# A change to a kernel

A Trainium2 kernel in raw Bass. Each change is traced through the code before it is run; then its result is given, and at the end why.

## The inputs

The reference program's inputs, by name, type and shape:

~~~text
x: float32 [16, 112, 256]
ctx_1024: float32 [16, 375, 256]
fside_BxSxS2_0: float32 [16, 112, 375]
mask_BxSxS2_ik1: int32 [16, 112, 375]
g_xattn: float32 [1]
g_ffn: float32 [1]
L0_xattn_wq_k: float32 [256, 256]
L0_xattn_wq_b: float32 [256]
L0_xattn_wk_k: float32 [256, 256]
L0_xattn_wk_b: float32 [256]
L0_xattn_wv_k: float32 [256, 256]
L0_xattn_wv_b: float32 [256]
L0_xattn_wo_k: float32 [256, 256]
L0_xattn_wo_b: float32 [256]
L0_ffn_norm_weight: float32 [256]
L0_ffn_router_w: float32 [8, 256]
L0_ffn_sw1: float32 [256, 1024]
L0_ffn_sb1: float32 [1024]
L0_ffn_sw2: float32 [1024, 256]
L0_ffn_sb2: float32 [256]
L0_ffn_ew1: float32 [8, 256, 1024]
L0_ffn_eb1: float32 [8, 1024]
L0_ffn_ew2: float32 [8, 1024, 256]
L0_ffn_eb2: float32 [8, 256]
~~~

## The kernel

This version passes the check below. Parts that the changes do not touch are left out, as marked.

~~~python
from contextlib import ExitStack
import concourse.bass as bass
from concourse import mybir
F32, F16, I32 = mybir.dt.float32, mybir.dt.float16, mybir.dt.int32
ALU = mybir.AluOpType
ACT = mybir.ActivationFunctionType
AX = mybir.AxisListType
P = 128
B, S, D = 16, 112, 256
S2, H = 375, 16
DH = D // H
T = B * S
NT = T // P
NTP = 8
KC = 3
KP = S2 // KC
ND = D // P
E, F = 8, 1024
NF = F // P
TILE = 256
ST = T // TILE
RT = (2 * T + E * (TILE - 1)) // TILE
ZT = -(-(RT + 2) // (B - 2))
ROWS = ZT * (B - 2) * TILE
YROWS = (E + B - 2) * TILE
assert YROWS >= RT * TILE and ROWS >= (RT + 2) * TILE
SMALLS = 9
ZEROS = (ZT + 1) * (B - 2)
QB = 4
QC = B // QB
Q_TILES = [range(-(-c * QB * S // P), -(-(c + 1) * QB * S // P)) for c in range(QC)]
W_ORDER = (1, 0, 2, 3)
HI, LO = 0, 1
PASSES = ((HI, HI), (HI, LO), (LO, HI))
ORDER = [h + d for h in range(0, H, 4) for d in (0, 2, 1, 3)]
SLOT = 64
STACK = 3 * DH
Q_PARTS, K_PARTS = (HI, LO, HI), (HI, HI, LO)
BACK = 4
LN_EPS, RMS_EPS = 1e-5, 1e-8
BIG = 3.0e38
def flamingo_block(nc, x, ctx, gp, mask, g_xattn, g_ffn, wq, bq, wk, bk, wv, bv, wo, bo, nw, router,
                   sw1, sb1, sw2, sb2, ew1, eb1, ew2, eb2, out):
    x_rows = x.rearrange("b s d -> (b s) d")
    out_rows = out.rearrange("b s d -> (b s) d")
    k_scratch = nc.dram_tensor("k_scratch", (B, H, STACK, S2), F16, kind="Internal").ap()
    q_scratch = nc.dram_tensor("q_scratch", (H, STACK, T), F16, kind="Internal").ap()
    x_sent = nc.dram_tensor("x_sent", (ROWS, 2 * D), F16, kind="Internal").ap()
    y_sent = nc.dram_tensor("y_sent", (YROWS, D), F32, kind="Internal").ap()
    with ExitStack() as st:
        def sb(name, shape, dt):
            return st.enter_context(nc.sbuf_tensor(name, shape, dt))
        def sem(name):
            return st.enter_context(nc.semaphore(name))
        x_sb = sb("x_sb", [P, NT, D], F32)
        xnT = sb("xnT", [P, 2, ND, T], F16)
        oT = xnT
        x2T = xnT
        qT = sb("qT", [P, 2, ND, T], F16)
        xpair = qT[:, :, :, :].rearrange("p a b t -> p (a b t)").rearrange("p (i c) -> p i c", i=NT)
        arena = sb("arena", [P, H // 2 * T // 2], F32)
        q_stack = arena[:, :].bitcast(F16).rearrange("p (j t) -> p j t", j=H // 2)
        hid32 = arena[:, 0:NF * TILE].rearrange("p (f n) -> p f n", f=NF)
        hid = arena[:, NF * TILE:2 * NF * TILE].bitcast(F16).rearrange("p (a f n) -> p a f n", a=2, f=NF)
        back = arena[:, 0:BACK * 2 * D].rearrange("p (a c d) -> p a c d", a=BACK, c=2)
        xn2 = arena[:, 0:NT * D].rearrange("p (i d) -> p i d", i=NT)
        qb = sb("qb", [P, 2, H // 2, S], F16)
        kst_all = sb("kst", [P, H * S2], F16)
# ... lines 69 to 91 left out
        nw_bc = sb("nw_bc", [P, D], F32)
# ... lines 93 to 103 left out
        mv = sb("mv", [P, NT, 2], F32)
        nrm = sb("nrm", [P, 8, NT], F32)
        rt = sb("rt", [P, 6, NT, E], F32)
        order = sb("order", [P, E], F32)
        before = sb("before", [P, 2, NTP + NT, E], F32)
        top = sb("top", [P, 10, NT], F32)
        count16 = sb("count16", [P, 3, NT, E], F16)
        est = sb("est", [P, 6, E + E], F32)
        est_i = sb("est_i", [P, 2, E], I32)
        tile_of = sb("tile_of", [P, E + 2], I32)
        slots = sb("slots", [P, 2, NT], I32)
        w1s = sb("w1s", [P, ND, F], F32)
        w2s = sb("w2s", [P, NF, D], F32)
        wstage = w2s[:, :, :].rearrange("p (n c) d -> p n c d", n=4)
# ... lines 118 to 120 left out
        PAD = 2 * DH
        values_pad = [w[0:KP, 1].rearrange("p a n c -> p (a n c)").bitcast(F32)[:, 0:KC * (H + 1) * PAD].rearrange(
            "p (c n) -> p c n", c=KC) for w in (w1, w2)]
        xn = w1[:, 0].rearrange("p a c f -> p (a c f)").bitcast(F32).rearrange("p (i d) -> p i d", d=D)
        NX = 2 * ND * F // 2 // D
        xin = sb("xin", [P, TILE // P, 2 * D], F16)
        xT = sb("xT", [P, 2 * ND, TILE], F16)
        y_sb = sb("y_sb", [P, TILE // P, D], F32)
        zero = y_sb[:, :, :].rearrange("p a d -> p (a d)").bitcast(F16)
        ps = st.enter_context(nc.psum_tensor("ps", [P, 8, 512], F32))
        SC, PT, OB, PR = (0, 1), (2, 3), (4, 5), (6, 7)
        in_x, in_w = [sem(f"in_x{n}") for n in range(2)], [sem(f"in_wa{n}") for n in range(4)]
# ... lines 133 to 136 left out
        consts = sem("consts")
# ... lines 138 to 152 left out
        o_read, rr_made, rT_mm, rT_made = sem("o_read"), sem("rr_made"), sem("rT_mm"), sem("rT_made")
        ri_made, oT_hi, oT_lo = sem("ri_made"), sem("oT_hi"), sem("oT_lo")
        pj_mm, x2_made = sem("pj_mm"), sem("x2_made")
        n2a, n2_made, n2_hi, n2_lo = sem("n2a"), sem("n2_made"), sem("n2_hi"), sem("n2_lo")
        n2_T, n2_Ts, rl_mm = sem("n2_T"), sem("n2_Ts"), sem("rl_mm")
        z_done = sem("z_done")
        gap_zero, pad_zero, sent_zero, sum_zero = sem("gap_zero"), sem("pad_zero"), sem("sent_zero"), sem("sum_zero")
        cnt_made, rank_mm, slot_made, tiles_made, scattered = (
            sem("cnt_made"), sem("rank_mm"), sem("slot_made"), sem("tiles_made"), sem("scattered"))
# ... lines 162 to 164 left out
        x_in = sem("x_in")
        xT_mm, xT_made = sem("xT_mm"), sem("xT_made")
        h_mm, h_relu, h_hi, h_split = sem("h_mm"), sem("h_relu"), sem("h_hi"), sem("h_split")
        y_mm, y_made, y_out = sem("y_mm"), sem("y_made"), sem("y_out")
        back_in = [sem(f"back_in{p}") for p in range(BACK)]
        mixed, out_done = sem("mixed"), sem("out_done")
        block = st.enter_context(nc.Block())
        SC_FREE, PROBS_FREE, PT_FREE, AT_FREE, O_FREE, Y_FREE = 2, 4, 2, 2, 2, 16
        def bank(n, rows, cols):
            return ps[0:rows, n, 0:cols]
        def turned_ctx(k):
            return ps[:, PR[k], 0:KC * P].bitcast(F16).rearrange("p (a c n) -> p a c n", a=2, c=KC)
        def turned_sums(p):
            return ps[:, OB[p], 256:256 + ND * S].rearrange("p (c q) -> p c q", c=ND)
        @block.sync
        def _(sp):
            half = NT // 2
            w_of = (wq, wk, wv, wo)
            def load_x(n):
                rows = slice(n * half * P, (n + 1) * half * P)
                sp.dma_start(x_sb[:, n * half:(n + 1) * half], x_rows[rows].rearrange("(i p) d -> p i d", p=P)).then_inc(in_x[n], 16)
            def load_attention_weights(n):
                sp.dma_start(wstage[:, n], w_of[n].rearrange("(c p) n -> p c n", p=P)).then_inc(in_w[n], 16)
            def load_context(b, p):
                sp.dma_start(ctx_in[:, p], ctx[bass.ds(b, 1)].rearrange("a (c p) d -> p (a c) d", p=KP)).then_inc(in_ctx[p], 16)
            def load_sides(b, p):
                sp.dma_start(mask_in[:, p], mask[bass.ds(b, 1)].rearrange("a q k -> q (a k)")).then_inc(in_mask[p], 16)
                sp.dma_start(gp_in[:, p], gp[bass.ds(b, 1)].rearrange("a q k -> q (a k)")).then_inc(in_gp[p], 16)
# ... lines 193 to 228 left out
            def load_weights(e):
                if e > 0:
                    sp.wait_ge(w1_lo, e + 1)
                sp.dma_start(w1s[:, :, :], ew1[e].rearrange("(c p) f -> p c f", p=P)).then_inc(in_w1, 16)
                if e > 0:
                    sp.wait_ge(w2_lo, e + 1)
                sp.dma_start(w2s[:, :, :], ew2[e].rearrange("(c p) d -> p c d", p=P)).then_inc(in_w2, 16)
            restack_keys(0, 0)
            sp.wait_ge(gap_zero, 1)
            def restack_queries(c):
                cols = slice(c * QB * S, (c + 1) * QB * S)
                sp.wait_ge(q_hi, ND * (c + 1))
                sp.wait_ge(q_lo, ND * (c + 1))
                for m in range(ND):
                    for n, a in enumerate(Q_PARTS):
                        sp.dma_start(q_scratch[m * H // ND:(m + 1) * H // ND, n * DH:(n + 1) * DH, cols], qT[:, a, m, cols]).then_inc(q_out, 16)
                sp.wait_ge(q_out, 96 * (c + 1))
                for par in range(2):
                    sp.dma_start(q_stack[par * SLOT:par * SLOT + STACK, :, cols],
                                 q_scratch[:, :, cols].rearrange("(j e) r t -> e r j t", e=2)[par]).then_inc(q_in[c], 16)
            restack_queries(0)
            sp.wait_ge(sent_zero, 1)
            def send_zeros(t):
                for k in range(ZT):
                    sp.dma_start(x_sent[bass.ds((t * ZT + k) * TILE, TILE)].rearrange("(a p) c -> p a c", p=P),
                                 zero.rearrange("p (a c) -> p a c", a=2)).then_inc(z_done, 16)
                sp.dma_start(y_sent[bass.ds((t + E) * TILE, TILE)].rearrange("(a p) d -> p a d", p=P), y_sb[:, :, :]).then_inc(z_done, 16)
            def step(t, p, more):
                if more:
                    turned, next_t = sp.compute_val(7 * t + 5), sp.compute_val(t + 1)
                    sp.wait_ge(in_x[0], 16)
                    sp.wait_ge(prep_mm, turned)
                    sp.wait_ge(ctx_lo, next_t)
                    sp.wait_ge(neg_made, next_t)
                    load_context(t + 2, p)
                    load_sides(t + 2, p)
                restack_keys(t + 1, 1 - p)
                if isinstance(t, int) and t + 1 < QC:
                    restack_queries(t + 1)
                if isinstance(t, int) and t + 1 == QC:
                    sp.wait_ge(small_T, 2)
                    sp.dma_start(w1s[:, :, :], sw1.rearrange("(c p) f -> p c f", p=P)).then_inc(in_w1, 16)
                    sp.wait_ge(w_lo, 4)
                    sp.dma_start(w2s[:, :, :], sw2.rearrange("(c p) d -> p c d", p=P)).then_inc(in_w2, 16)
                if more:
                    send_zeros(t)
# ... lines 275 to 283 left out
            load_weights(0)
            sp.wait_ge(av_made, H // 2 * B + AT_FREE)
            sp.dma_start(b2_bc, eb2.partition_broadcast(P)).then_inc(in_b2, 16)
            def load_tile(r):
                sp.dma_start(xin[:, :, :], x_sent[bass.ds(r * TILE, TILE)].rearrange("(a p) c -> p a c", p=P)).then_inc(x_in, 16)
            def store_tile(r):
                sp.wait_ge(xT_mm, r + 2)
                load_tile(r + 2)
                sp.wait_ge(y_made, 2 * r + 2 * ST + 4)
                sp.dma_start(y_sent[bass.ds(r * TILE, TILE)].rearrange("(a p) c -> p a c", p=P), y_sb[:, :, :]).then_inc(y_out, 16)
            load_weights(1)
            sp.wait_ge(scattered, 16 * 2 * NT)
            load_tile(0)
            sp.wait_ge(xT_mm, 1)
            load_tile(1)
            sp.wait_ge(tiles_made, 1)
            for e in range(E):
                first = sp.value_load(tile_of[0:1, e:e + 1], min_val=e, max_val=RT)
                end = sp.value_load(tile_of[0:1, e + 1:e + 2], min_val=e + 1, max_val=RT)
                if e + 2 < E:
                    load_weights(e + 2)
                with sp.Fori(first, end) as r:
                    store_tile(r)
            for i in range(NT):
                sp.wait_ge(mixed, i + 1)
                sp.dma_start(out_rows[i * P:(i + 1) * P], x_sb[:, i]).then_inc(out_done, 16)
            sp.wait_ge(out_done, 16 * NT)
        @block.gpsimd
        def _(pool):
            pool.memset(ident[:, :], 0.0).then_inc(consts, 1)
            pool.wait_ge(consts, 1)
            pool.affine_select(out=ident[:, :], in_=ident[:, :], compare_op=ALU.not_equal, fill=1.0,
                               base=0, pattern=[[-1, P]], channel_multiplier=1).then_inc(consts, 1)
            pool.wait_ge(consts, 2)
            pool.tensor_copy(ident16[:, :], ident[:, :]).then_inc(consts, 1)
            pool.memset(ones16[:, :], 1.0).then_inc(consts, 1)
            pool.wait_ge(consts, 4)
            pool.memset(arena[32:64, :], 0.0).then_inc(gap_zero, 1)
            pool.wait_ge(gap_zero, 1)
            def make_neg(b, p, n):
                loaded = pool.compute_val(16 * n)
                pool.wait_ge(consts, 4)
                pool.wait_ge(in_mask[p], loaded)
                pool.tensor_scalar(neg[:, p], mask_in[:, p], 1.0e9, -1.0e9, ALU.mult, ALU.add).then_inc(neg_made, 1)
            def take_queries(b, p):
                rows = slice(0, SLOT + STACK)
                pool.tensor_copy(qb[rows, p], q_stack[rows, :, bass.ds(b * S, S)]).then_inc(qb_made, 1)
            def split_context(b, p, n, turned):
                loaded = pool.compute_val(16 * n)
                now = pool.compute_val(b + 1)
                pool.wait_ge(consts, 4)
                pool.wait_ge(in_ctx[p], loaded)
                if turned is not None:
                    pool.wait_ge(prep_mm, turned)
                pool.tensor_copy(ctx_pair[:, HI], ctx_in[:, p]).then_inc(ctx_hi, 1)
                pool.wait_ge(consts, 4)
                pool.wait_ge(ctx_hi, now)
                pool.tensor_tensor(ctx_pair[:, LO], ctx_in[:, p], ctx_pair[:, HI], ALU.subtract).then_inc(ctx_lo, 1)
# ... lines 342 to 351 left out
            take_queries(1, 1)
            pool.memset(tri[:, :], 0.0).then_inc(consts, 1)
            pool.wait_ge(consts, 5)
            pool.affine_select(out=tri[:, :], in_=tri[:, :], compare_op=ALU.is_ge, fill=1.0,
                               base=0, pattern=[[-1, P]], channel_multiplier=1).then_inc(consts, 1)
            for e in range(E):
                pool.memset(order[:, e:e + 1], float(E - e)).then_inc(sum_zero, 1)
            pool.memset(before[:, :, :, :], 0.0).then_inc(sum_zero, 1)
            pool.memset(est[:, :, :], 0.0).then_inc(sum_zero, 1)
            def step(t, p, n):
                turned = pool.compute_val(7 * t + 9)
                split_context(t + 2, p, n, turned)
                done = pool.compute_val(16 * t + 16 + SC_FREE)
                pool.wait_ge(consts, 4)
                pool.wait_ge(sc_read, done)
                make_neg(t + 2, p, n)
                take_queries(t + 2, p)
# ... lines 369 to 380 left out
            pool.tensor_copy(w2[:, 0, HI], w2s[:, :, :]).then_inc(w2_hi, 1)
            def split_low(n, p):
                pool.wait_ge(w1_hi, n + 1)
                pool.tensor_tensor(w1[:, p, LO], w1s[:, :, :], w1[:, p, HI], ALU.subtract).then_inc(w1_lo, 1)
                pool.wait_ge(w2_hi, n + 1)
                pool.tensor_tensor(w2[:, p, LO], w2s[:, :, :], w2[:, p, HI], ALU.subtract).then_inc(w2_lo, 1)
            split_low(0, 0)
            pool.wait_ge(bo_made, 1)
            pool.wait_ge(xn_made, NT)
            pool.tensor_tensor(x_sb[:, :, :], x_sb[:, :, :], bo_bc[:, :].unsqueeze(1).to_broadcast([P, NT, D]), ALU.add).then_inc(resid, 1)
            for i in range(NT):
                pool.wait_ge(n2_made, i + 1)
                pool.wait_ge(n2_hi, i + 1)
                pool.tensor_tensor(xpair[:, i, D:2 * D], xn2[:, i], xpair[:, i, 0:D], ALU.subtract).then_inc(n2_lo, 1)
            split_low(1, 1)
            pool.wait_ge(n2_lo, NT)
            pool.wait_ge(slot_made, 1)
            pool.wait_ge(z_done, 16 * ZEROS)
            for i in range(NT):
                for j in range(2):
                    pool.indirect_dma_start(x_sent[:, :], bass.IndirectOffsetOnAxis(ap=slots[:, j, i:i + 1], axis=0),
                                            xpair[:, i], None).then_inc(scattered, 16)
            for n in range(2, E + 1):
                split_low(n, n % 2)
            pool.wait_ge(tiles_made, 1)
            last = pool.value_load(tile_of[0:1, E:E + 1], min_val=E, max_val=RT)
            stored = pool.compute_val(last * 16 + Y_FREE)
            pool.wait_ge(slot_made, 1)
            pool.wait_ge(y_out, stored)
            for i in range(NT):
                if i >= BACK:
                    pool.wait_ge(mixed, i - BACK + 1)
                for j in range(2):
                    pool.indirect_dma_start(back[:, i % BACK, j], None, y_sent[:, :],
                                            bass.IndirectOffsetOnAxis(ap=slots[:, j, i:i + 1], axis=0)
                                            ).then_inc(back_in[i % BACK], 16)
        @block.scalar
        def _(act):
            def weights_high(n):
                act.wait_ge(in_w[n], 16)
                act.activation(wpair[:, n, HI], wstage[:, n], ACT.Copy, scale=0.25 if n == 0 else 1.0).then_inc(w_hi, 1)
            def turned_high(tiles):
                for i in tiles:
                    act.wait_ge(xn_T, i + 1)
                    act.activation(xnT[:, HI, :, i * P:(i + 1) * P], bank(i % 4, P, D).rearrange("p (c t) -> p c t", c=ND),
                                   ACT.Copy).then_inc(xn_hi, 1)
            def queries_high(c):
                for m in range(ND):
                    act.wait_ge(q_mm, ND * c + m + 1)
                    act.activation(qT[:, HI, m, c * QB * S:(c + 1) * QB * S], bank(OB[m], P, QB * S), ACT.Identity,
                                   bias=bcol[:, m:m + 1]).then_inc(q_hi, 1)
# ... lines 432 to 451 left out
            def head_columns(p, first, end):
                return values_pad[p][:, first:end, 0:H * PAD].rearrange("p c (h e) -> p c h e", h=H)[:, :, :, DH:PAD]
            def take_sums(t, p):
                act.wait_ge(rT_mm, t + 1)
                act.wait_ge(o_read, t + O_FREE)
                act.activation(rT[:, :, :], turned_sums(p), ACT.Copy).then_inc(rT_made, 1)
            def split_out(t):
                act.wait_ge(o_read, t + 1 + O_FREE)
                act.activation(oT[:, HI, :, bass.ds(t * S, S)], o32[:, :, :], ACT.Copy).then_inc(oT_hi, 1)
# ... lines 461 to 486 left out
            def step(t, p, first=False, prep=True):
                act.wait_ge(rr_made, t + 1)
                pieces = {2: 0, 3: 1, 6: 2, 8: 3, 11: 4, 14: 5}
                for n in range(H):
                    act.wait_ge(sc_read, 16 * t + n + 1 + SC_FREE)
                    act.activation(probs[:, n % 4], probs[:, n % 4], ACT.Exp, bias=negmax[:, p, n:n + 1], scale=-1.0,
                                   accum_out=rowsum[:, p, ORDER[n]:ORDER[n] + 1]).then_inc(exp_made, 1)
                    if n == 0 and not first:
                        prep_piece(t, 6, p)
                    if prep and n in pieces:
                        prep_piece(t + 1, pieces[n], 1 - p)
                    if n == 5 and not first:
                        take_sums(t - 1, 1 - p)
                    if n == 8 and not first:
                        split_out(t - 1)
# ... lines 502 to 508 left out
            act.wait_ge(dve_ask, 2)
            act.activation(nrm[:, 1], nrm[:, 0], ACT.Sqrt).then_inc(act_gave, 1)
            def turned(i):
                act.wait_ge(n2_T, i + 1)
                act.activation(x2T[:, :, :, i * P:(i + 1) * P].rearrange("p a c t -> p (a c) t"),
                               ps[:, i % 4, 0:D].bitcast(F16).rearrange("p (c t) -> p c t", t=P), ACT.Copy).then_inc(n2_Ts, 1)
            for i in range(NT):
                act.wait_ge(n2_made, i + 1)
                act.activation(xpair[:, i, 0:D], xn2[:, i], ACT.Copy).then_inc(n2_hi, 1)
                if i >= 2:
                    turned(i - 2)
            turned(NT - 2)
            turned(NT - 1)
            def split_high(n, p):
                act.wait_ge(in_w1, 16 * n + 16)
                act.activation(w1[:, p, HI], w1s[:, :, :], ACT.Copy).then_inc(w1_hi, 1)
            def activate(i, e):
                for f in range(NF):
                    act.wait_ge(h_mm, NF * i + (f | 1) + 1)
                    act.activation(hid32[:, f], ps[:, f // 2 % 4, f % 2 * TILE:(f % 2 + 1) * TILE], ACT.Relu,
                                   bias=b1[:, f, e:e + 1]).then_inc(h_relu, 1)
            def take_tile(r):
                act.wait_ge(xT_mm, r + 1)
                act.activation(xT[:, :, :], ps[:, 6, 0:2 * TILE].bitcast(F16).rearrange("p (c t) -> p c t", c=2 * ND),
                               ACT.Copy).then_inc(xT_made, 1)
# ... lines 534 to 595 left out
            def turn_gp(b, p, n):
                pe.wait_ge(in_gp[p], 16 * n)
                pe.wait_ge(prep_lo, 2 * b + 1)
                for c in range(KC):
                    mm = pe.transpose(ps[0:KP, PR[0], c * S:(c + 1) * S], gp_in[:, p, c * KP:(c + 1) * KP], ident[0:S, 0:S])
                mm.then_inc(prep_mm, 1)
# ... lines 602 to 626 left out
            def turn_sums(t, p):
                pe.wait_ge(rr_made, t + 1 + O_FREE)
                for c in range(ND):
                    mm = pe.transpose(turned_sums(p)[:, c], rrow[:, c * H // ND:(c + 1) * H // ND].rearrange("q h d -> q (h d)"),
                                      ident[0:S, 0:S])
                mm.then_inc(rT_mm, 1)
# ... lines 633 to 641 left out
            def turn_probs(t, n):
                pe.wait_ge(exp_made, 16 * t + n + 1)
                pe.wait_ge(pt_read, 16 * t + n + 1)
                for c in range(KC):
                    mm = pe.transpose(ps[0:KP, PT[n % 2], c * S:(c + 1) * S], probs[:, n % 4, c * KP:(c + 1) * KP], ident[0:S, 0:S])
                mm.then_inc(pt_made, 1)
# ... lines 648 to 681 left out
            def step(t, p, loads, loaded, loaded_next, first=False, prep=True):
                for n in range(H):
                    turn_probs(t, n)
                    if n + 4 < H:
                        scores(t, n + 4, p, loaded)
                    elif prep:
                        scores(t + 1, n + 4 - H, 1 - p, loaded_next)
                    if n % 2 == 0:
                        if n > 0:
                            values(t, n - 2, p)
                        elif not first:
                            values(t - 1, H - 2, 1 - p)
                    if n == 3 and not first:
                        turn_sums(t - 1, 1 - p)
                    if prep:
                        prep_slot(t + 1, n, 1 - p, loads)
# ... lines 698 to 759 left out
            def shared_tile(i):
                hidden(0, lambda a, k: x2T[:, a, k, bass.ds(i * TILE, TILE)])
                if isinstance(i, int) and i == 0:
                    rank_pairs()
                if isinstance(i, int) and i == ST - 1:
                    turn_tile(0)
                results(i, 0)
# ... lines 767 to 792 left out
        def _(dve):
            steps = [0]
            def then(ins):
                steps[0] += 1
                ins.then_inc(dve_step, 1)
                dve.wait_ge(dve_step, steps[0])
            def inverse_root(gave):
                dve.wait_ge(act_gave, gave)
                then(dve.reciprocal(nrm[:, 3], nrm[:, 1]))
                then(dve.tensor_tensor(nrm[:, 3], nrm[:, 3], nrm[:, 0], ALU.mult))
                then(dve.tensor_tensor(nrm[:, 3], nrm[:, 3], nrm[:, 1], ALU.add))
                then(dve.tensor_scalar(nrm[:, 3], nrm[:, 3], 0.5, None, ALU.mult))
                then(dve.reciprocal(nrm[:, 2], nrm[:, 3]))
# ... lines 806 to 814 left out
            def weights_low(n):
                dve.wait_ge(w_hi, W_ORDER.index(n) + 1)
                if n == 0:
                    dve.scalar_tensor_tensor(wpair[:, 0, LO], wstage[:, 0], 0.25, wpair[:, 0, HI], ALU.mult, ALU.subtract).then_inc(w_lo, 1)
                else:
                    dve.tensor_tensor(wpair[:, n, LO], wstage[:, n], wpair[:, n, HI], ALU.subtract).then_inc(w_lo, 1)
            def norm_x(tiles):
                for i in tiles:
                    if i >= NX:
                        dve.wait_ge(xn_T, i - NX + 1)
                    dve.tensor_scalar(xn[:, i % NX], x_sb[:, i], mv[:, i, 0:1], nrm[:, 2, i:i + 1], ALU.subtract, ALU.mult).then_inc(xn_made, 1)
            def turned_low(tiles):
                for i in tiles:
                    dve.wait_ge(xn_hi, i + 1)
                    cols = slice(i * P, (i + 1) * P)
                    dve.tensor_tensor(xnT[:, LO, :, cols], bank(i % 4, P, D).rearrange("p (c t) -> p c t", c=ND),
                                      xnT[:, HI, :, cols], ALU.subtract).then_inc(xn_lo, 1)
# ... lines 832 to 837 left out
            def keys_low(b, m):
                dve.wait_ge(prep_act, 7 * b + 3 + m)
                dve.scalar_tensor_tensor(kT[:, LO, m], bank(PR[m], P, S2), bcol[:, 2 + m:3 + m], kT[:, HI, m],
                                         ALU.add, ALU.subtract).then_inc(prep_lo, 1)
# ... lines 842 to 879 left out
            def weigh(t, n, p):
                dve.wait_ge(pt_made, 16 * t + n + 1 + PROBS_FREE)
                dve.wait_ge(av_made, 8 * t + n // 2 - 1 + AT_FREE)
                dve.tensor_tensor(probsT[:, n % 4], bank(PT[n % 2], KP, KC * S).rearrange("p (c q) -> p c q", c=KC),
                                  gpT[:, p], ALU.mult).then_inc(pt_read, 1)
# ... lines 885 to 891 left out
            def divide(t, p):
                dve.wait_ge(av_made, 8 * t + 8 + AT_FREE)
                dve.wait_ge(rT_made, t + 1)
                dve.tensor_tensor(o32[:, :, :], bank(OB[p], P, ND * S).rearrange("p (c q) -> p c q", c=ND), rT[:, :, :],
                                  ALU.mult).then_inc(o_read, 1)
            def split_out(t):
                dve.wait_ge(oT_hi, t + 1)
                cols = bass.ds(t * S, S)
                dve.tensor_tensor(oT[:, LO, :, cols], o32[:, :, :], oT[:, HI, :, cols], ALU.subtract).then_inc(oT_lo, 1)
            for n in range(3):
                mask_scores(0, n, 0)
            def step(t, p, first=False, prep=True):
                for n in range(H):
                    if n + 3 < H:
                        mask_scores(t, n + 3, p)
                    elif prep:
                        mask_scores(t + 1, n + 3 - H, 1 - p)
                    weigh(t, n, p)
                    if prep and n in (5, 7):
                        keys_low(t + 1, (n - 5) // 2)
                    if n == 1 and not first:
                        invert_sums(t - 1, 1 - p)
                    if n == 6 and not first:
                        divide(t - 1, 1 - p)
                    if n == 9 and not first:
                        split_out(t - 1)
# ... lines 918 to 937 left out
            then(last)
            then(dve.tensor_scalar(nrm[:, 4], mv[:, :, 1], LN_EPS, RMS_EPS, ALU.add, ALU.mult))
            dve.tensor_tensor(nrm[:, 0], nrm[:, 4], mv[:, :, 1], ALU.add).then_inc(dve_ask, 1)
            inverse_root(3)
            for i in range(NT):
                dve.tensor_scalar(xn2[:, i], x_sb[:, i], mv[:, i, 0:1], nrm[:, 2, i:i + 1], ALU.subtract, ALU.mult).then_inc(n2a, 1)
                dve.wait_ge(n2a, i + 1)
                dve.tensor_tensor(xn2[:, i], xn2[:, i], nw_bc[:, :], ALU.mult).then_inc(n2_made, 1)
            dve.wait_ge(rl_mm, NT)
            dve.wait_ge(sum_zero, E + 2)
            logit = ps[:, PR[1], P:P + NT * E].rearrange("p (i e) -> p i e", e=E)
            def spread(col):
                return col.unsqueeze(2).to_broadcast([P, NT, E])
            def choose(src, n):
                then(dve.tensor_reduce(top[:, n], src, AX.X, ALU.max))
                then(dve.tensor_tensor(rt[:, 3], src, spread(top[:, n]), ALU.is_equal))
                then(dve.tensor_tensor(rt[:, 3], rt[:, 3], order[:, :].unsqueeze(1).to_broadcast([P, NT, E]), ALU.mult))
                then(dve.tensor_reduce(top[:, 2], rt[:, 3], AX.X, ALU.max))
                then(dve.tensor_tensor(rt[:, n], rt[:, 3], spread(top[:, 2]), ALU.is_equal))
            def running(buf, n, pad, steps):
                for k in range(steps):
                    src, to = buf(k % 2), buf((k + 1) % 2)
                    then(dve.tensor_tensor(to[:, pad:pad + n], src[:, pad:pad + n], src[:, pad - 2 ** k:pad - 2 ** k + n], ALU.add))
# ... lines 961 to 965 left out
            running(lambda k: before[:, k], NT, NTP, 4)
            then(dve.tensor_copy(count16[:, 1], before[:, 0, NTP - 1:NTP - 1 + NT]))
            dve.tensor_copy(count16[:, 2, 0], before[:, 0, NTP + NT - 1]).then_inc(cnt_made, 1)
            def place_pairs():
                dve.wait_ge(rank_mm, 2)
                then(dve.tensor_scalar(est_i[:, 0, :], ps[:, PR[1], NT * E:(NT + 1) * E], 1.0, float(TILE - 1), ALU.max, ALU.add))
                then(dve.tensor_scalar(est_i[:, 1, :], est_i[:, 0, :], TILE.bit_length() - 1, None, ALU.arith_shift_right))
                then(dve.tensor_copy(est[:, 0, E:2 * E], est_i[:, 1, :]))
                running(lambda k: est[:, k], E, E, 3)
                dve.tensor_copy(tile_of[:, 0:E + 1], est[:, 1, E - 1:2 * E]).then_inc(tiles_made, 1)
                then(dve.tensor_scalar(est[:, 4, 0:E], est[:, 1, E - 1:2 * E - 1], float(TILE), None, ALU.mult))
                then(dve.tensor_tensor(rt[:, 4], bank(PR[1], P, NT * E).rearrange("p (i e) -> p i e", e=E),
                                       est[:, 4, 0:E].unsqueeze(1).to_broadcast([P, NT, E]), ALU.add))
                then(dve.tensor_tensor(rt[:, 2:4], rt[:, 0:2], rt[:, 4].unsqueeze(1).to_broadcast([P, 2, NT, E]), ALU.mult))
                then(dve.tensor_reduce(top[:, 4:6], rt[:, 2:4], AX.X, ALU.add))
                dve.tensor_copy(slots[:, :, :], top[:, 4:6]).then_inc(slot_made, 1)
                dve.tensor_copy(top[:, 6:8], top[:, 0:2]).then_inc(dve_ask, 1)
            dve.sem_inc(y_made, 2)
            dve.sem_inc(y_out, Y_FREE)
            def split_hidden(i):
                for g in range(NF // 2):
                    two = slice(2 * g, 2 * g + 2)
                    dve.wait_ge(h_relu, NF * i + 2 * g + 2)
                    dve.tensor_copy(hid[:, HI, two], hid32[:, two]).then_inc(h_hi, 1)
                    dve.wait_ge(h_hi, (NF // 2) * i + g + 1)
                    dve.tensor_tensor(hid[:, LO, two], hid32[:, two], hid[:, HI, two], ALU.subtract).then_inc(h_split, 1)
            def split_high(n, p):
                dve.wait_ge(in_w2, 16 * n + 16)
                dve.tensor_copy(w2[:, p, HI], w2s[:, :, :]).then_inc(w2_hi, 1)
            def shared_tile(i):
                split_hidden(i)
                for a in range(TILE // P):
                    dve.wait_ge(y_mm, 2 * i + a + 1)
                    row = bass.ds(2 * i + a, 1)
                    dve.scalar_tensor_tensor(x_sb[:, row].rearrange("p a d -> p (a d)"), ps[:, 4 + a, 0:D], gates[:, 1:2],
                                             x_sb[:, row].rearrange("p a d -> p (a d)"), ALU.mult, ALU.add).then_inc(y_made, 1)
            then(dve.tensor_scalar(sb2_bc[:, :], sb2_bc[:, :], gates[:, 1:2], None, ALU.mult))
            shared_tile(0)
            place_pairs()
            split_high(1, 1)
            then(dve.tensor_tensor(x_sb[:, :, :], x_sb[:, :, :], sb2_bc[:, :].unsqueeze(1).to_broadcast([P, NT, D]), ALU.add))
            with dve.Fori(1, ST) as i:
                shared_tile(i)
            dve.wait_ge(act_gave, 4)
            then(dve.tensor_scalar(top[:, 6:8], top[:, 6:8], 1.0, None, ALU.add))
# ... lines 1011 to 1015 left out
            then(dve.tensor_tensor(top[:, 6:8], top[:, 6:8], top[:, 9].unsqueeze(1).to_broadcast([P, 2, NT]), ALU.mult))
            dve.wait_ge(z_done, 16 * ZEROS)
            dve.wait_ge(in_b2, 16)
            dve.wait_ge(tiles_made, 1)
            for e in range(E):
                first = dve.value_load(tile_of[0:1, e:e + 1], min_val=e, max_val=RT)
                end = dve.value_load(tile_of[0:1, e + 1:e + 2], min_val=e + 1, max_val=RT)
                if e + 1 < E:
                    split_high(e + 2, e % 2)
                with dve.Fori(first, end) as r:
                    split_hidden(r + ST)
                    dve.wait_ge(y_out, 16 * r + Y_FREE)
                    for a in range(TILE // P):
                        dve.wait_ge(y_mm, 2 * r + 2 * ST + a + 1)
                        dve.tensor_tensor(y_sb[:, a], ps[:, 4 + a, 0:D], b2_bc[:, e], ALU.add).then_inc(y_made, 1)
            for i in range(NT):
                p = i % BACK
                dve.wait_ge(back_in[p], 32 * (i // BACK + 1))
                then(dve.scalar_tensor_tensor(x_sb[:, i], back[:, p, 0], top[:, 6, i:i + 1], x_sb[:, i], ALU.mult, ALU.add))
                dve.scalar_tensor_tensor(x_sb[:, i], back[:, p, 1], top[:, 7, i:i + 1], x_sb[:, i], ALU.mult, ALU.add).then_inc(mixed, 1)
_INS = ['x', 'ctx_1024', 'fside_BxSxS2_0', 'mask_BxSxS2_ik1', 'g_xattn', 'g_ffn', 'L0_xattn_wq_k', 'L0_xattn_wq_b',
        'L0_xattn_wk_k', 'L0_xattn_wk_b', 'L0_xattn_wv_k', 'L0_xattn_wv_b', 'L0_xattn_wo_k', 'L0_xattn_wo_b',
        'L0_ffn_norm_weight', 'L0_ffn_router_w', 'L0_ffn_sw1', 'L0_ffn_sb1', 'L0_ffn_sw2', 'L0_ffn_sb2',
        'L0_ffn_ew1', 'L0_ffn_eb1', 'L0_ffn_ew2', 'L0_ffn_eb2']
_OUTS = [((B, S, D), 'float32')]
def kernel(**inputs):
# ... lines 1042 to 1047 left out
    for name in _INS:
        a = _np.ascontiguousarray(inputs[name])
        arrays[f"in_{name}_dram"] = a
        args.append(nc.dram_tensor(f"in_{name}_dram", a.shape, _mybir.dt.from_np(a.dtype), kind="ExternalInput").ap())
    for i, (shape, dtype) in enumerate(_OUTS):
        dt = _mybir.dt.from_np(_np.dtype(dtype))
        args.append(nc.dram_tensor(f"out_{i}_dram", shape, dt, kind="ExternalOutput").ap())
# ... lines 1055 to 1059 left out
~~~

## The check

Each version is built for the chip and then run in the instruction-level simulator with its race detector on. The run must end, and the outputs must be finite and agree with the reference within bounds. A version can fail by a data race, a semaphore race, a deadlock, NaN or inf, wrong values, a read of memory that it has not written, or a refusal by the build. The simulator fills memory that was never written with NaN and refuses most reads of bytes that still belong to an earlier tile.

## Change 1, to the kernel above

~~~diff
--- before.py
+++ after.py
@@ -22,10 +22,11 @@
 RT = (2 * T + E * (TILE - 1)) // TILE
 ZT = -(-(RT + 2) // (B - 2))
 ROWS = ZT * (B - 2) * TILE
-YROWS = (E + B - 2) * TILE
-assert YROWS >= RT * TILE and ROWS >= (RT + 2) * TILE
+assert ROWS >= (RT + 2) * TILE
+RW = 2 * D + 4
+YROWS = 2 + 2 * T
 SMALLS = 9
-ZEROS = (ZT + 1) * (B - 2)
+ZEROS = B - 2
 QB = 4
 QC = B // QB
 Q_TILES = [range(-(-c * QB * S // P), -(-(c + 1) * QB * S // P)) for c in range(QC)]
@@ -36,7 +37,7 @@
 SLOT = 64
 STACK = 3 * DH
 Q_PARTS, K_PARTS = (HI, LO, HI), (HI, HI, LO)
-BACK = 4
+BACK = 2
 LN_EPS, RMS_EPS = 1e-5, 1e-8
 BIG = 3.0e38
 def flamingo_block(nc, x, ctx, gp, mask, g_xattn, g_ffn, wq, bq, wk, bk, wv, bv, wo, bo, nw, router,
@@ -45,8 +46,8 @@
     out_rows = out.rearrange("b s d -> (b s) d")
     k_scratch = nc.dram_tensor("k_scratch", (B, H, STACK, S2), F16, kind="Internal").ap()
     q_scratch = nc.dram_tensor("q_scratch", (H, STACK, T), F16, kind="Internal").ap()
-    x_sent = nc.dram_tensor("x_sent", (ROWS, 2 * D), F16, kind="Internal").ap()
-    y_sent = nc.dram_tensor("y_sent", (YROWS, D), F32, kind="Internal").ap()
+    x_sent = nc.dram_tensor("x_sent", (ROWS, RW), F16, kind="Internal").ap()
+    y_back = nc.dram_tensor("y_back", (YROWS, D), F32, kind="Internal").ap()
     with ExitStack() as st:
         def sb(name, shape, dt):
             return st.enter_context(nc.sbuf_tensor(name, shape, dt))
@@ -56,13 +57,15 @@
         xnT = sb("xnT", [P, 2, ND, T], F16)
         oT = xnT
         x2T = xnT
-        qT = sb("qT", [P, 2, ND, T], F16)
-        xpair = qT[:, :, :, :].rearrange("p a b t -> p (a b t)").rearrange("p (i c) -> p i c", i=NT)
+        qT_all = sb("qT", [P, max(2 * ND * T, NT * RW)], F16)
+        qT = qT_all[:, 0:2 * ND * T].rearrange("p (a b t) -> p a b t", a=2, b=ND)
+        xpair = qT_all[:, 0:NT * RW].rearrange("p (i c) -> p i c", i=NT)
+        xwords = qT_all[:, 0:NT * RW].bitcast(F32).rearrange("p (i c) -> p i c", i=NT)[:, :, D:D + 2]
         arena = sb("arena", [P, H // 2 * T // 2], F32)
         q_stack = arena[:, :].bitcast(F16).rearrange("p (j t) -> p j t", j=H // 2)
         hid32 = arena[:, 0:NF * TILE].rearrange("p (f n) -> p f n", f=NF)
         hid = arena[:, NF * TILE:2 * NF * TILE].bitcast(F16).rearrange("p (a f n) -> p a f n", a=2, f=NF)
-        back = arena[:, 0:BACK * 2 * D].rearrange("p (a c d) -> p a c d", a=BACK, c=2)
+        back = arena[:, 0:NT * 2 * D].rearrange("p (i c d) -> p i c d", i=NT, c=2)
         xn2 = arena[:, 0:NT * D].rearrange("p (i d) -> p i d", i=NT)
         qb = sb("qb", [P, 2, H // 2, S], F16)
         kst_all = sb("kst", [P, H * S2], F16)
@@ -111,6 +114,9 @@
         est = sb("est", [P, 6, E + E], F32)
         est_i = sb("est_i", [P, 2, E], I32)
         tile_of = sb("tile_of", [P, E + 2], I32)
+        token_row = sb("token_row", [P, NT], I32)
+        words = sb("words", [P, TILE // P, 2], F32)
+        dest = sb("dest", [P, TILE // P], I32)
         slots = sb("slots", [P, 2, NT], I32)
         w1s = sb("w1s", [P, ND, F], F32)
         w2s = sb("w2s", [P, NF, D], F32)
@@ -123,7 +129,7 @@
             "p (c n) -> p c n", c=KC) for w in (w1, w2)]
         xn = w1[:, 0].rearrange("p a c f -> p (a c f)").bitcast(F32).rearrange("p (i d) -> p i d", d=D)
         NX = 2 * ND * F // 2 // D
-        xin = sb("xin", [P, TILE // P, 2 * D], F16)
+        xin = sb("xin", [P, TILE // P, RW], F16)
         xT = sb("xT", [P, 2 * ND, TILE], F16)
         y_sb = sb("y_sb", [P, TILE // P, D], F32)
         zero = y_sb[:, :, :].rearrange("p a d -> p (a d)").bitcast(F16)
@@ -153,7 +159,7 @@
         o_read, rr_made, rT_mm, rT_made = sem("o_read"), sem("rr_made"), sem("rT_mm"), sem("rT_made")
         ri_made, oT_hi, oT_lo = sem("ri_made"), sem("oT_hi"), sem("oT_lo")
         pj_mm, x2_made = sem("pj_mm"), sem("x2_made")
-        n2a, n2_made, n2_hi, n2_lo = sem("n2a"), sem("n2_made"), sem("n2_hi"), sem("n2_lo")
+        root_made, n2_made, n2_hi, n2_lo = sem("root_made"), sem("n2_made"), sem("n2_hi"), sem("n2_lo")
         n2_T, n2_Ts, rl_mm = sem("n2_T"), sem("n2_Ts"), sem("rl_mm")
         z_done = sem("z_done")
         gap_zero, pad_zero, sent_zero, sum_zero = sem("gap_zero"), sem("pad_zero"), sem("sent_zero"), sem("sum_zero")
@@ -165,11 +171,12 @@
         x_in = sem("x_in")
         xT_mm, xT_made = sem("xT_mm"), sem("xT_made")
         h_mm, h_relu, h_hi, h_split = sem("h_mm"), sem("h_relu"), sem("h_hi"), sem("h_split")
-        y_mm, y_made, y_out = sem("y_mm"), sem("y_made"), sem("y_out")
-        back_in = [sem(f"back_in{p}") for p in range(BACK)]
+        y_mm, y_made, y_out, y_free = sem("y_mm"), sem("y_made"), sem("y_out"), sem("y_free")
+        words_taken, word_made, dest_cmp = sem("words_taken"), sem("word_made"), sem("dest_cmp")
+        back_in = [sem(f"back_in{n}") for n in range(NT // BACK)]
         mixed, out_done = sem("mixed"), sem("out_done")
         block = st.enter_context(nc.Block())
-        SC_FREE, PROBS_FREE, PT_FREE, AT_FREE, O_FREE, Y_FREE = 2, 4, 2, 2, 2, 16
+        SC_FREE, PROBS_FREE, PT_FREE, AT_FREE, O_FREE, Y_FREE = 2, 4, 2, 2, 2, 1
         def bank(n, rows, cols):
             return ps[0:rows, n, 0:cols]
         def turned_ctx(k):
@@ -249,10 +256,8 @@
             restack_queries(0)
             sp.wait_ge(sent_zero, 1)
             def send_zeros(t):
-                for k in range(ZT):
-                    sp.dma_start(x_sent[bass.ds((t * ZT + k) * TILE, TILE)].rearrange("(a p) c -> p a c", p=P),
-                                 zero.rearrange("p (a c) -> p a c", a=2)).then_inc(z_done, 16)
-                sp.dma_start(y_sent[bass.ds((t + E) * TILE, TILE)].rearrange("(a p) d -> p a d", p=P), y_sb[:, :, :]).then_inc(z_done, 16)
+                sp.dma_start(x_sent[bass.ds(t * ZT * TILE, ZT * TILE)].rearrange("(a p) c -> p a c", p=P),
+                             zero[:, 0:RW].unsqueeze(1).to_broadcast([P, ZT * TILE // P, RW])).then_inc(z_done, 16)
             def step(t, p, more):
                 if more:
                     turned, next_t = sp.compute_val(7 * t + 5), sp.compute_val(t + 1)
@@ -286,16 +291,9 @@
             sp.dma_start(b2_bc, eb2.partition_broadcast(P)).then_inc(in_b2, 16)
             def load_tile(r):
                 sp.dma_start(xin[:, :, :], x_sent[bass.ds(r * TILE, TILE)].rearrange("(a p) c -> p a c", p=P)).then_inc(x_in, 16)
-            def store_tile(r):
-                sp.wait_ge(xT_mm, r + 2)
-                load_tile(r + 2)
-                sp.wait_ge(y_made, 2 * r + 2 * ST + 4)
-                sp.dma_start(y_sent[bass.ds(r * TILE, TILE)].rearrange("(a p) c -> p a c", p=P), y_sb[:, :, :]).then_inc(y_out, 16)
             load_weights(1)
             sp.wait_ge(scattered, 16 * 2 * NT)
             load_tile(0)
-            sp.wait_ge(xT_mm, 1)
-            load_tile(1)
             sp.wait_ge(tiles_made, 1)
             for e in range(E):
                 first = sp.value_load(tile_of[0:1, e:e + 1], min_val=e, max_val=RT)
@@ -303,11 +301,23 @@
                 if e + 2 < E:
                     load_weights(e + 2)
                 with sp.Fori(first, end) as r:
-                    store_tile(r)
-            for i in range(NT):
-                sp.wait_ge(mixed, i + 1)
-                sp.dma_start(out_rows[i * P:(i + 1) * P], x_sb[:, i]).then_inc(out_done, 16)
-            sp.wait_ge(out_done, 16 * NT)
+                    now = sp.compute_val(r + 1)
+                    sp.wait_ge(in_x[0], 16)
+                    sp.wait_ge(xT_mm, now)
+                    sp.wait_ge(words_taken, now)
+                    load_tile(r + 1)
+            done = sp.compute_val(end + Y_FREE)
+            sp.wait_ge(in_x[0], 16)
+            sp.wait_ge(y_free, done)
+            for n in range(NT // BACK):
+                sp.dma_start(back[:, n * BACK:(n + 1) * BACK].rearrange("p i c d -> p i (c d)"),
+                             y_back[2 + n * BACK * 2 * P:2 + (n + 1) * BACK * 2 * P].rearrange("(i p c) d -> p i (c d)", p=P, c=2)
+                             ).then_inc(back_in[n], 16)
+            for n in range(NT // BACK):
+                sp.wait_ge(mixed, (n + 1) * BACK)
+                rows, tiles = slice(n * BACK * P, (n + 1) * BACK * P), slice(n * BACK, (n + 1) * BACK)
+                sp.dma_start(out_rows[rows].rearrange("(i p) d -> p i d", p=P), x_sb[:, tiles]).then_inc(out_done, 16)
+            sp.wait_ge(out_done, 16 * NT // BACK)
         @block.gpsimd
         def _(pool):
             pool.memset(ident[:, :], 0.0).then_inc(consts, 1)
@@ -358,6 +368,8 @@
                 pool.memset(order[:, e:e + 1], float(E - e)).then_inc(sum_zero, 1)
             pool.memset(before[:, :, :, :], 0.0).then_inc(sum_zero, 1)
             pool.memset(est[:, :, :], 0.0).then_inc(sum_zero, 1)
+            pool.iota(token_row[:, :], [[2 * P, NT]], base=2, channel_multiplier=2).then_inc(sum_zero, 1)
+            pool.wait_ge(sum_zero, E + 3)
             def step(t, p, n):
                 turned = pool.compute_val(7 * t + 9)
                 split_context(t + 2, p, n, turned)
@@ -388,11 +400,9 @@
             pool.wait_ge(bo_made, 1)
             pool.wait_ge(xn_made, NT)
             pool.tensor_tensor(x_sb[:, :, :], x_sb[:, :, :], bo_bc[:, :].unsqueeze(1).to_broadcast([P, NT, D]), ALU.add).then_inc(resid, 1)
-            for i in range(NT):
-                pool.wait_ge(n2_made, i + 1)
-                pool.wait_ge(n2_hi, i + 1)
-                pool.tensor_tensor(xpair[:, i, D:2 * D], xn2[:, i], xpair[:, i, 0:D], ALU.subtract).then_inc(n2_lo, 1)
             split_low(1, 1)
+            pool.tensor_copy(xwords[:, :, 0], token_row[:, :]).then_inc(word_made, 1)
+            pool.wait_ge(word_made, 2)
             pool.wait_ge(n2_lo, NT)
             pool.wait_ge(slot_made, 1)
             pool.wait_ge(z_done, 16 * ZEROS)
@@ -400,20 +410,22 @@
                 for j in range(2):
                     pool.indirect_dma_start(x_sent[:, :], bass.IndirectOffsetOnAxis(ap=slots[:, j, i:i + 1], axis=0),
                                             xpair[:, i], None).then_inc(scattered, 16)
-            for n in range(2, E + 1):
-                split_low(n, n % 2)
             pool.wait_ge(tiles_made, 1)
-            last = pool.value_load(tile_of[0:1, E:E + 1], min_val=E, max_val=RT)
-            stored = pool.compute_val(last * 16 + Y_FREE)
-            pool.wait_ge(slot_made, 1)
-            pool.wait_ge(y_out, stored)
-            for i in range(NT):
-                if i >= BACK:
-                    pool.wait_ge(mixed, i - BACK + 1)
-                for j in range(2):
-                    pool.indirect_dma_start(back[:, i % BACK, j], None, y_sent[:, :],
-                                            bass.IndirectOffsetOnAxis(ap=slots[:, j, i:i + 1], axis=0)
-                                            ).then_inc(back_in[i % BACK], 16)
+            for e in range(E):
+                first = pool.value_load(tile_of[0:1, e:e + 1], min_val=e, max_val=RT)
+                end = pool.value_load(tile_of[0:1, e + 1:e + 2], min_val=e + 1, max_val=RT)
+                if e + 1 < E:
+                    split_low(e + 2, e % 2)
+                with pool.Fori(first, end) as r:
+                    made, gone = pool.compute_val(2 * r + 2 * ST + 4), pool.compute_val(32 * r + 32)
+                    pool.wait_ge(consts, 4)
+                    pool.wait_ge(y_made, made)
+                    for a in range(TILE // P):
+                        pool.indirect_dma_start(y_back[:, :], bass.IndirectOffsetOnAxis(ap=dest[:, a:a + 1], axis=0),
+                                                y_sb[:, a], None).then_inc(y_out, 16)
+                    pool.wait_ge(consts, 4)
+                    pool.wait_ge(y_out, gone)
+                    pool.sem_inc(y_free, 1)
         @block.scalar
         def _(act):
             def weights_high(n):
@@ -512,9 +524,10 @@
                 act.wait_ge(n2_T, i + 1)
                 act.activation(x2T[:, :, :, i * P:(i + 1) * P].rearrange("p a c t -> p (a c) t"),
                                ps[:, i % 4, 0:D].bitcast(F16).rearrange("p (c t) -> p c t", t=P), ACT.Copy).then_inc(n2_Ts, 1)
+            act.wait_ge(root_made, 1)
             for i in range(NT):
                 act.wait_ge(n2_made, i + 1)
-                act.activation(xpair[:, i, 0:D], xn2[:, i], ACT.Copy).then_inc(n2_hi, 1)
+                act.activation(xpair[:, i, 0:D], xn2[:, i], ACT.Copy, scale=nrm[:, 2, i:i + 1]).then_inc(n2_hi, 1)
                 if i >= 2:
                     turned(i - 2)
             turned(NT - 2)
@@ -938,13 +951,19 @@
             then(last)
             then(dve.tensor_scalar(nrm[:, 4], mv[:, :, 1], LN_EPS, RMS_EPS, ALU.add, ALU.mult))
             dve.tensor_tensor(nrm[:, 0], nrm[:, 4], mv[:, :, 1], ALU.add).then_inc(dve_ask, 1)
+            def center(tiles):
+                for i in tiles:
+                    dve.scalar_tensor_tensor(xn2[:, i], x_sb[:, i], mv[:, i, 0:1], nw_bc[:, :], ALU.subtract, ALU.mult).then_inc(n2_made, 1)
+            center(range(2))
             inverse_root(3)
+            dve.sem_inc(root_made, 1)
+            center(range(2, NT))
             for i in range(NT):
-                dve.tensor_scalar(xn2[:, i], x_sb[:, i], mv[:, i, 0:1], nrm[:, 2, i:i + 1], ALU.subtract, ALU.mult).then_inc(n2a, 1)
-                dve.wait_ge(n2a, i + 1)
-                dve.tensor_tensor(xn2[:, i], xn2[:, i], nw_bc[:, :], ALU.mult).then_inc(n2_made, 1)
+                dve.wait_ge(n2_hi, i + 1)
+                dve.scalar_tensor_tensor(xpair[:, i, D:2 * D], xn2[:, i], nrm[:, 2, i:i + 1], xpair[:, i, 0:D],
+                                         ALU.mult, ALU.subtract).then_inc(n2_lo, 1)
             dve.wait_ge(rl_mm, NT)
-            dve.wait_ge(sum_zero, E + 2)
+            dve.wait_ge(sum_zero, E + 3)
             logit = ps[:, PR[1], P:P + NT * E].rearrange("p (i e) -> p i e", e=E)
             def spread(col):
                 return col.unsqueeze(2).to_broadcast([P, NT, E])
@@ -952,8 +971,8 @@
                 then(dve.tensor_reduce(top[:, n], src, AX.X, ALU.max))
                 then(dve.tensor_tensor(rt[:, 3], src, spread(top[:, n]), ALU.is_equal))
                 then(dve.tensor_tensor(rt[:, 3], rt[:, 3], order[:, :].unsqueeze(1).to_broadcast([P, NT, E]), ALU.mult))
-                then(dve.tensor_reduce(top[:, 2], rt[:, 3], AX.X, ALU.max))
-                then(dve.tensor_tensor(rt[:, n], rt[:, 3], spread(top[:, 2]), ALU.is_equal))
+                then(dve.tensor_reduce(top[:, 2 + n], rt[:, 3], AX.X, ALU.max))
+                then(dve.tensor_tensor(rt[:, n], rt[:, 3], spread(top[:, 2 + n]), ALU.is_equal))
             def running(buf, n, pad, steps):
                 for k in range(steps):
                     src, to = buf(k % 2), buf((k + 1) % 2)
@@ -966,6 +985,7 @@
             running(lambda k: before[:, k], NT, NTP, 4)
             then(dve.tensor_copy(count16[:, 1], before[:, 0, NTP - 1:NTP - 1 + NT]))
             dve.tensor_copy(count16[:, 2, 0], before[:, 0, NTP + NT - 1]).then_inc(cnt_made, 1)
+            dve.tensor_copy(xwords[:, :, 1], top[:, 2]).then_inc(word_made, 1)
             def place_pairs():
                 dve.wait_ge(rank_mm, 2)
                 then(dve.tensor_scalar(est_i[:, 0, :], ps[:, PR[1], NT * E:(NT + 1) * E], 1.0, float(TILE - 1), ALU.max, ALU.add))
@@ -981,7 +1001,7 @@
                 dve.tensor_copy(slots[:, :, :], top[:, 4:6]).then_inc(slot_made, 1)
                 dve.tensor_copy(top[:, 6:8], top[:, 0:2]).then_inc(dve_ask, 1)
             dve.sem_inc(y_made, 2)
-            dve.sem_inc(y_out, Y_FREE)
+            dve.sem_inc(y_free, Y_FREE)
             def split_hidden(i):
                 for g in range(NF // 2):
                     two = slice(2 * g, 2 * g + 2)
@@ -1002,9 +1022,12 @@
             then(dve.tensor_scalar(sb2_bc[:, :], sb2_bc[:, :], gates[:, 1:2], None, ALU.mult))
             shared_tile(0)
             place_pairs()
+            shared_tile(1)
             split_high(1, 1)
+            shared_tile(2)
+            dve.wait_ge(y_made, 2 * 3 + 2)
             then(dve.tensor_tensor(x_sb[:, :, :], x_sb[:, :, :], sb2_bc[:, :].unsqueeze(1).to_broadcast([P, NT, D]), ALU.add))
-            with dve.Fori(1, ST) as i:
+            with dve.Fori(3, ST) as i:
                 shared_tile(i)
             dve.wait_ge(act_gave, 4)
             then(dve.tensor_scalar(top[:, 6:8], top[:, 6:8], 1.0, None, ALU.add))
@@ -1016,6 +1039,10 @@
             then(dve.tensor_tensor(top[:, 6:8], top[:, 6:8], top[:, 9].unsqueeze(1).to_broadcast([P, 2, NT]), ALU.mult))
             dve.wait_ge(z_done, 16 * ZEROS)
             dve.wait_ge(in_b2, 16)
+            def take_words(r):
+                dve.wait_ge(x_in, 16 * r + 16)
+                dve.tensor_copy(words[:, :, :], xin[:, :, 2 * D:RW].bitcast(F32)).then_inc(words_taken, 1)
+            take_words(0)
             dve.wait_ge(tiles_made, 1)
             for e in range(E):
                 first = dve.value_load(tile_of[0:1, e:e + 1], min_val=e, max_val=RT)
@@ -1024,15 +1051,19 @@
                     split_high(e + 2, e % 2)
                 with dve.Fori(first, end) as r:
                     split_hidden(r + ST)
-                    dve.wait_ge(y_out, 16 * r + Y_FREE)
+                    dve.wait_ge(words_taken, r + 1)
+                    dve.wait_ge(y_free, r + Y_FREE)
+                    dve.scalar_tensor_tensor(dest[:, :], words[:, :, 1], float(E - e), words[:, :, 0], ALU.not_equal, ALU.add).then_inc(dest_cmp, 1)
+                    dve.wait_ge(dest_cmp, r + 1)
+                    take_words(r + 1)
                     for a in range(TILE // P):
                         dve.wait_ge(y_mm, 2 * r + 2 * ST + a + 1)
                         dve.tensor_tensor(y_sb[:, a], ps[:, 4 + a, 0:D], b2_bc[:, e], ALU.add).then_inc(y_made, 1)
             for i in range(NT):
-                p = i % BACK
-                dve.wait_ge(back_in[p], 32 * (i // BACK + 1))
-                then(dve.scalar_tensor_tensor(x_sb[:, i], back[:, p, 0], top[:, 6, i:i + 1], x_sb[:, i], ALU.mult, ALU.add))
-                dve.scalar_tensor_tensor(x_sb[:, i], back[:, p, 1], top[:, 7, i:i + 1], x_sb[:, i], ALU.mult, ALU.add).then_inc(mixed, 1)
+                if i % BACK == 0:
+                    dve.wait_ge(back_in[i // BACK], 16)
+                then(dve.scalar_tensor_tensor(x_sb[:, i], back[:, i, 0], top[:, 6, i:i + 1], x_sb[:, i], ALU.mult, ALU.add))
+                dve.scalar_tensor_tensor(x_sb[:, i], back[:, i, 1], top[:, 7, i:i + 1], x_sb[:, i], ALU.mult, ALU.add).then_inc(mixed, 1)
 _INS = ['x', 'ctx_1024', 'fside_BxSxS2_0', 'mask_BxSxS2_ik1', 'g_xattn', 'g_ffn', 'L0_xattn_wq_k', 'L0_xattn_wq_b',
         'L0_xattn_wk_k', 'L0_xattn_wk_b', 'L0_xattn_wv_k', 'L0_xattn_wv_b', 'L0_xattn_wo_k', 'L0_xattn_wo_b',
         'L0_ffn_norm_weight', 'L0_ffn_router_w', 'L0_ffn_sw1', 'L0_ffn_sb1', 'L0_ffn_sw2', 'L0_ffn_sb2',
~~~

### Trace

1. The hunks, in order.
- Constants: RW = 516, YROWS = 3586, ZEROS = 14, BACK = 2. Others follow: T = 1792, NT = 14, ST = 7, RT = 21, ZT = 2, ROWS = 7168.
- DRAM: `x_sent` rows widen to RW, and `y_back` replaces `y_sent`.
- SBUF: `qT_all`, `xpair`, `xwords`, a longer `back`, new `token_row`, `words`, `dest`, wider `xin`.
- Semaphores: `root_made` for `n2a`; new `y_free`, `words_taken`, `word_made`, `dest_cmp`; seven `back_in`; Y_FREE = 1.
- SP: one zeroing DMA per step, `load_tile(r + 1)` in the loop, plain loads of `back`, paired output stores.
- Pool: `iota`, the word copy, `split_low` inside the expert loop, scatters to `y_back`; the n2 low parts leave.
- ScalarE: `n2_hi` gains a per-partition scale.
- VectorE: `center`, low parts, `top[:, 2 + n]`, word copy, moved shared tiles, `take_words`, `dest`, final mix.

2. Do the views fit? `qT_all` holds max(7168, 7224) = 7224 halves. As F32 that is 3612 = 14 * 258 words, and columns 256:258 are halves 512:516, beside the hi and lo parts. `back` needs 14 * 512 = 7168 words; `arena` has 8 * 896 = 7168. It fits exactly. SBUF growth is 112 + 56 + 16 + 8 + 16 = 208 bytes per partition. `xin[:, :, 2 * D:RW].bitcast(F32)` has row step 516 and offset 512, both even, so the F32 view is 4-byte aligned.

3. Zeroing. Each of 14 steps writes ZT * TILE = 512 rows from `zero[:, 0:RW]` with a step-0 source; `zero` has 1024 halves. All 7168 rows are covered. The count is 14 * 16, which `z_done` waits of 16 * ZEROS demand. A DMA source may repeat, by the Trainium skill's DMA page. `y_back` is not zeroed, so every row that is read must be scattered to; step 8 takes that up.

4. Can ScalarE read `nrm[:, 2]` early? `then(dve.reciprocal(nrm[:, 2], nrm[:, 3]))` waits for completion, and only then does `dve.sem_inc(root_made, 1)` run. ScalarE has `act.wait_ge(root_made, 1)`. The first two `center` calls need only `mv`, `x_sb` and `nw_bc`, the first two complete at `then(last)`; they write `xn2` in `arena`, whose query reads all preceded the attention result. The product is (x - mean) * nw, then the scale: the old value with factors reordered. The skill's ScalarE page permits a `[128,1]` scale.

5. Can the n2 loops block? VectorE issues all 14 `n2_made` before it waits for `n2_hi`. ScalarE's `turned(i - 2)` needs `n2_T` of tile i - 2, thus low part i - 2, which needs `n2_hi` i - 1, already given. The chain advances. `xn2` is not overwritten by `hid32` until matmuls that follow all `n2_lo`.

6. Words. `iota` gives 2 + 256*i + 2*p, that is 2 + 2 * token. Pool waits `sum_zero` E + 3, so `token_row` is complete. Pool converts it to F32; values stay below 3586, exact. VectorE writes `top[:, 2]`, the first choice's E - e, completed by `then` in `choose`. Both increments are needed by `pool.wait_ge(word_made, 2)`. `split_low(1, 1)` before it needs VectorE's `split_high(1, 1)`, now after `shared_tile(1)`; shared tiles 1 and 2 use weights slot 0 and do not need the scatter. `turn_tile(0)` comes only at tile 6. No cycle shows.

7. The bias add on `x_sb`: initial `y_made` 2 plus three tiles times 2 is 8, and the wait is `2 * 3 + 2` = 8. The in-place add therefore follows the three updates, and `then` precedes `Fori(3, ST)`.

8. Destinations. For expert e, `words[:, :, 1] != E - e` gives 0 for a first choice and 1 for a second, plus 2 + 2 * token. So the 3584 pairs fill rows 2..3585 once each. A padding row holds zeros: 0 != E - e gives 1, so row 1. The rows are read back as token-major pairs from 2, gate 6 for c = 0 and gate 7 for c = 1. No read touches row 1, and no read row is unwritten.

9. Is row 1 a race? The two scatters of one tile have no wait between them:
`pool.indirect_dma_start(y_back[:, :], ... dest[:, a:a + 1] ...)`.
When a last tile holds fewer than 128 pairs, both halves carry padding and both write row 1. One DMA may also name it often. The Trainium skill says that duplicates leave one writer's data; row 1 is never read, so values are safe. Whether the detector objects turns on how it resolves indirect rows. The 28 scatters to `x_sent` also run unordered, but on distinct rows, so they do not settle an exact-row detector. This stays as a risk. Tiles are separated by the `y_out` wait.

10. Tile loop, r = 0. `take_words(0)` waits `x_in` 16; SP had issued `load_tile(0)`. SP then waits `xT_mm` 1 and `words_taken` 1 before `load_tile(1)` overwrites `xin`. VectorE waits `y_free` 1, met by its own `sem_inc`; pool cannot add earlier, since it needs `y_made` 18. It computes `dest`, waits `dest_cmp` 1, then `take_words(1)` overwrites `words` safely. After 2 + 14 + 2 = 18, pool scatters, waits `y_out` 32, and increments `y_free` to 2.
At r = 5: `y_free` 6 requires five pool completions, `y_made` 28 = 2 + 14 + 12, `y_out` 192.
At the last r = end - 1: `take_words(end)` waits 16*(end + 1), and SP issued end + 1 loads. The highest row is 22 * 256 - 1 = 5631, below 7168.

11. Expert boundary. SP's first load in expert e sits behind `load_weights(e + 2)`, which waits `w1_lo` and `w2_lo` of e + 3. Pool's `split_low(e + 2, e % 2)` comes after the previous expert's last scatter. That scatter needs its `y_made`, whose `take_words` load was issued by SP in the previous expert. VectorE runs `split_high(e + 2, e % 2)` before the new tiles, and its weights come from `load_weights(e + 1)`, one trip earlier. Some of `route` and the ScalarE loop is not printed, so the `w1_hi` position is not judged. The printed links form no cycle, and e = 6, 7 load nothing.

12. End. SP waits `y_free` = end + 1, all pool increments plus VectorE's one; each follows completed `y_out`. So `y_back` has landed, and `hid32` and `hid` have been consumed before `back` overwrites `arena`. Seven loads give 16 each on separate semaphores; VectorE waits at even i. Stores wait `mixed` 2, 4, ..., 14, and 16 * NT // BACK = 112 is seven stores.

13. Weighing: the counts, lifetimes and arithmetic close. The riskiest new access for values is `back` over `arena`, closed by `sp.wait_ge(y_free, done)`. The remaining doubt is the unordered duplicate writes to dump row 1, a possible race and not a certain one, plus the unprinted `w1_hi` placement. A pass is forecast.

Verdict before the run: it passes the check (chance of passing: 70 in 100).

### Result

The version failed with a data race.

~~~text
RaceCondition: Single-core race (core 0)
WRITE(y_back) without proper synchronization with prior op WRITE(y_back) that updates y_out to 176, but this WRITE only waited on y_out >= 160. Both are SDMA packets (numbered per (queue, engine) ring, over the whole run, in the order their producers registered them): prior is packets on SWDGE queue 0 (qPoolDynamic) engines 5,6,7,8,9,10,11,12,13,14,15 (#38 on engine 0); current is packets on SWDGE queue 0 (qPoolDynamic) engines 0,1,2,3,4,5,6,7,8,9,10,11,12,13,14,15 (#39 on engine 0): the two DMAs spray these bytes over their engines differently (or the simulator does not know which engine move [cut]
Prior Instruction I-1307 :  PL DMACopy out=[dt.float32@y_back_set:[[256, 3586], [1, 256]]] in=[dt.float32@y_sb_set:[[512, 128], [1, 256]], dt.int32@dest_set:[[2, 128], [1, 1]], R[Pool_last_index_1305]] queue=qPoolDynamic mode=Copy oob_is_err=True cce_op=AluOpType.bypass single_packet=False ant_dge_precooked=False  update:S[y_out]+=16
Current Instruction I-1310 :  PL DMACopy out=[dt.float32@y_back_set:[[256, 3586], [1, 256]]] in=[dt.float32@y_sb_set+256:[[512, 128], [1, 256]], dt.int32@dest_set+1:[[2, 128], [1, 1]], R[Pool_last_index_1308]] queue=qPoolDynamic mode=Copy oob_is_err=True cce_op=AluOpType.bypass single_packet=False ant_dge_precooked=False  update:S[y_out]+=16
~~~

## Trying a fix

Step 9 of the trace raised this. I-1307 scatters through `dest_set`, I-1310 through `dest_set+1`: halves `a` = 0 and 1 of one tile. The prior reaches `y_out` 176 = 160 + 16, while the current waited only for 160 = 5 * 32, so this is r = 5. Both write dump row 1; the repair needs a wait between the halves.

~~~diff
--- before.py
+++ after.py
@@ -419,4 +419,5 @@
                 with pool.Fori(first, end) as r:
                     made, gone = pool.compute_val(2 * r + 2 * ST + 4), pool.compute_val(32 * r + 32)
+                    half_gone = pool.compute_val(32 * r + 16)
                     pool.wait_ge(consts, 4)
                     pool.wait_ge(y_made, made)
@@ -424,4 +425,7 @@
                         pool.indirect_dma_start(y_back[:, :], bass.IndirectOffsetOnAxis(ap=dest[:, a:a + 1], axis=0),
                                                 y_sb[:, a], None).then_inc(y_out, 16)
+                        if a == 0:
+                            pool.wait_ge(consts, 4)
+                            pool.wait_ge(y_out, half_gone)
                     pool.wait_ge(consts, 4)
                     pool.wait_ge(y_out, gone)
~~~

Before tile r the count is 32 * r, so `32 * r + 16` is reached only when its first scatter has fully landed; the second is issued afterwards, and `gone` still closes the tile. No deadlock arises, since the first scatter waits for nothing new. The patch adds one Pool register value. Remaining risks are repeated row 1 names within one DMA, which this message does not report, and faults in the later tiles or the final mix that the stop hid. Chance of passing: 85 in 100.

The patched version passed the check.

The run confirms that the wait on `half_gone` orders the halves and that no later tile or the final mix fails the check; the patched version was not run on a chip. It over-orders: real rows differ, yet the two scatters of every tile lose their overlap. "the repair needs a wait between the halves" is false: a separate dump row per half, set where `dest` is made, would also part the writes.

## Why change 1 failed

The deciding rule is that two DMAs that write the same bytes need a wait between them: a write after an earlier write is not ordered even within one ring, and nothing is ordered across the engines over which the message says these bytes are spread. The message does not name the row; by step 8, row 1 is the only one that both halves can write. Before the change, one plain DMA in `store_tile` carried both halves to rows of their own in `y_sent`, padding included. On a chip dump row 1 is never read back, so only the checker objects.

The trace in hindsight. Step 9 kept the cause only "as a risk", because the verdict "turns on how it resolves indirect rows" and the 28 scatters to `x_sent` "do not settle an exact-row detector". Step 13 then called it "a possible race and not a certain one" and forecast a pass.

The clause about the 28 scatters is true, but the step stopped short of what they do show. The passing kernel also issues those 28 scatters with no wait between them, to one tensor, and passes. A detector that took a scatter as its whole tensor would have refused that kernel, so distinct rows were most likely what protected those writes. Equal rows in `y_back` should then have been taken as a likely race.

Step 9 also did not ask how often a last tile holds fewer than 128 pairs. With eight experts, about half of evenly spread remainders do so, and `ALU.max` with 1.0 in `place_pairs` gives an expert with no pairs a tile too, so on that spread at least one hit was nearly certain.

The `w1_hi` placement in step 11 was not the failure, and the patched version passes with it untouched. The counts of steps 2, 3, 7, 10 and 12 recompute.

To carry over. When a change scatters padding to a fixed dump row, check whether two scatters with no wait between them can both name that row, even if it is never read. Use the unordered scatters that the passing kernel already has to tell how finely the detector resolves rows.
